# A change to a kernel

A Trainium2 kernel in raw Bass. Each change is traced through the code before it is run; then its result is given, and at the end why.

## The inputs

From the reference program:

~~~python
kernel_name = 'mk_metaformer_d2_conv_nhwc768_r4_fcccb0'
~~~

The reference program's inputs, by name, type and shape:

~~~text
x: float32 [8, 16, 16, 192]
L0_conv_qkv_w: float32 [576, 192]
L0_conv_qkv_b: float32 [576]
L0_conv_proj_w: float32 [192, 192]
L0_conv_proj_b: float32 [192]
L0_conv_rel_pos_h: float32 [27, 16]
L0_conv_rel_pos_w: float32 [27, 16]
L0_ffn_Wg: float32 [192, 8]
L0_ffn_bg: float32 [8]
L0_ffn_W1: float32 [8, 192, 768]
L0_ffn_b1: float32 [8, 768]
L0_ffn_W2: float32 [8, 768, 192]
L0_ffn_b2: float32 [8, 192]
L1_conv_qkv_w: float32 [144, 48]
L1_conv_proj_w: float32 [192, 192]
L1_conv_proj_b: float32 [192]
L1_ffn_gate_w: float32 [8, 192]
L1_ffn_w1: float32 [8, 192, 768]
L1_ffn_b1: float32 [8, 768]
L1_ffn_w2: float32 [8, 768, 192]
L1_ffn_b2: float32 [8, 192]
~~~

## The kernel

This version passes the check below. Parts that the changes do not touch are left out, as marked.

~~~python
from contextlib import ExitStack
import concourse.bass as bass
from concourse import mybir
F32 = mybir.dt.float32
F32R = mybir.dt.float32r
BF16 = mybir.dt.bfloat16
I32 = mybir.dt.int32
ALU = mybir.AluOpType
ACT = mybir.ActivationFunctionType
AX = mybir.AxisListType
P = 128
IMGS, SIDE, C = 8, 16, 192
PIX = SIDE * SIDE
T = IMGS * PIX
TILES = T // P
KC = 96
BLKS = 4
BT = T // BLKS
TPB = BT // P
NEG = -float(2 ** 30)
WS, NH, HD = 14, 12, 16
# ... lines 22 to 39 left out
DIL = (1, 2, 3)
GRP, GCH = 4, C // 4
SPU = 8
E, F, FT = 8, 768, 768 // P
SLOTS = 42
# ... lines 45 to 47 left out
def build(nc, a, out):
    ctx = ExitStack()
    with ctx:
# ... lines 51 to 61 left out
        qkvd = dram("qkvd", [SPU * 3 * len(DIL), GRP, HD, PIX])
        y1d = dram("y1d", [GRP * len(DIL) * SPU, PIX, HD])
        x_sb = sb("x_sb", [P, TILES, C])
        xnT = sb("xnT", [P, 4096])
        xnT_v = xnT[0:KC, :].rearrange("p (k t) -> p k t", k=2)
        xn = sb("xn", [P, 2, TPB, C])
# ... lines 68 to 72 left out
        wqkv1 = sb("wqkv1", [KC, 3, KC])
# ... lines 74 to 86 left out
        nm = sb("nm", [HC, 2, BT], F32R)
        gw = sb("gw", [P, 2, TILES])
        gidx = sb("gidx", [P, SLOTS], I32)
        sidx = sb("sidx", [P, SLOTS], I32)
        gcur = sb("gcur", [P, 3], I32)
        scur = sb("scur", [P, 3], I32)
        te = sb("te", [1, SLOTS], I32)
        rt = sb("rt", [P, 2816])
        cstb = sb("cstb", [P, 3 * P + 2 * 32 + SLOTS], BF16)
# ... lines 96 to 99 left out
        ps = ctx.enter_context(nc.psum_tensor("ps", [P, 8, 512], F32))
        at = 0
        CST, CST_AT = {}, {}
        for name, n in (("ident", 128), ("tri", 128), ("iot", 128), ("ones", 128), ("rev", E), ("lt", E * E),
                        ("ida", 32), ("idb", 32), ("iots", SLOTS), ("sel", KC)):
            CST[name], CST_AT[name] = cst[:, at:at + n], at
            at += n
        ident = CST["ident"]
        trib, iotb, onesb = (cstb[:, i * P:(i + 1) * P] for i in range(3))
        idab, idbb, iotsb = cstb[:, 384:416], cstb[:, 416:448], cstb[:, 448:448 + SLOTS]
        def ar(word, shape, parts=P):
            n = 1
            for s in shape:
                n *= s
            v = arena[0:parts, word:word + n]
            names = "abcd"[:len(shape)]
            if len(shape) > 1:
                v = v.rearrange(f"p ({' '.join(names)}) -> p {' '.join(names)}",
                                **{k: s for k, s in zip(names, shape)})
            return v
        def xt_(word, shape, parts=P):
            n = 1
            for s in shape:
                n *= s
            v = xnT[0:parts, word:word + n]
            names = "abcd"[:len(shape)]
            if len(shape) > 1:
                v = v.rearrange(f"p ({' '.join(names)}) -> p {' '.join(names)}",
                                **{k: s for k, s in zip(names, shape)})
            return v
        padf = ar(0, [NH, PADS])
        qT = ar(2880, [2, T], KC)
        pt = [ar(6976 + 2048 * i, [T]) for i in range(3)]
        rn = [ar(13120 + 2048 * i, [T]) for i in range(2)]
        cq = ar(20336, [BT])
        ck = ar(20336 + BT, [BT])
        kpz = ar(13120 + 1024, [PADS], KC)
        kps = ar(13120 + 1024 + PADS, [2, PADS], KC)
        relt = [ar(17216 + 1176 * i, [WS, HG * WS], KC) for i in range(2)]
        wqk0 = ar(19568, [2, 4, KC], KC)
        fq = [ar(1536 * i, [HC, BT]) for i in range(2)]
        fk = [ar(3072 + 1536 * i, [HC, BT]) for i in range(2)]
        v0 = ar(6144, [2, 5, VS])
        pa = [ar(13224 + 1144 * i, [2, 2 * WA]) for i in range(2)]
        pb = [ar(13224 + 1144 * i + 784, [3, NB]) for i in range(2)]
        osb = ar(15512, [BT])
        ot = ar(16536, [2, BT], KC)
        vpad = ar(17560, [2, VS])
        xp = ar(18976, [2, BT], KC)
        mxa = ar(20000, [2, 4, HC])
        mxb = ar(20024, [2, HC])
        w1s = ar(0, [E, 2, F], KC + 1)
        w2s = ar(E * W1C, [E, FT, C])
        xn2 = w2s[:, E - 2:E].rearrange("p e f c -> p (e f c)")[:, 0:2 * TPB * C]\
            .rearrange("p (u t c) -> p u t c", u=2, t=TPB)
        lg = rt[0:E, 976:976 + 2 * BT].rearrange("p (u n) -> p u n", u=2)
        wcur = [[xt_(F * r, [F], KC + 1), rt[0:KC + 1, F * r:F * (r + 1)]] for r in range(3)]
        hidT = xt_(3 * F, [FT, P])
        xgT = xt_(4 * F, [2, P], KC + 1)
        xg = [xt_(4 * F + 2 * P + C * r, [C]) for r in range(3)]
        ys = [xt_(4 * F + 2 * P + C * 3, [C])] + [rt[:, 3 * F + C * r:3 * F + C * (r + 1)] for r in range(2)]
        b2s = xn[:, :, :, :].rearrange("p u t c -> p (u t) c")
        yt = ar(0, [TILES, 2, C])
        q0 = qq[:, :].rearrange("p (c h n) -> p c h n", c=CPB, h=HC)
        k0 = kk[:, :].rearrange("p (c h n) -> p c h n", c=CPB, h=HC)
        S = {}
        def s_(name):
            if name not in S:
                S[name] = sem(name)
            return S[name]
# ... lines 170 to 172 left out
        def normed(n, b):
            return xn[:, b % 2] if b < 2 or n % 2 == 0 else xn2[:, b % 2]
        def ln_statistics(v, n, turn):
# ... lines 176 to 189 left out
            nc.vector.tensor_scalar(veps[:], mv[:, :, :, 1], LN_EPS[n], None, ALU.add).then_inc(s_("ln_eps"), 1)
        def ln_normalise(v, n, turn):
# ... lines 192 to 199 left out
            nc.vector.tensor_scalar(newton[:], newton[:], -0.5, 1.5, ALU.mult, ALU.add).then_inc(s_("ln_step"), 1)
# ... lines 201 to 214 left out
        def ln_transpose(pe, n, b, u):
            source = xn[:, u] if n % 2 == 0 else normed(n, b)
            pe.wait_ge(s_("xn_ready"), n * BLKS + b + 1)
            pe.wait_ge(s_("tp_free"), n * BLKS + b + 1)
# ... lines 219 to 223 left out
        def ln_tensor(pe, n):
            with pe.Fori(0, 2) as turn:
# ... lines 226 to 230 left out
        def ln_copy(act, n, b):
            act.wait_ge(s_("xn_free"), n * BLKS + b + 1 + 2)
            u = b % 2 * 2
            nc.scalar.activation(xnT_v[:, :, b * BT:(b + 1) * BT], ps[0:KC, u:u + 2, :], ACT.Copy)\
                .then_inc(s_("tp_free"), 1)
# ... lines 236 to 240 left out
        def xnT_at(n, b):
            return n * BLKS + b + 3
# ... lines 243 to 261 left out
        def peeled(eng, body):
            body(0, True, False)
            with eng.Fori(1, BLKS - 1) as blk:
                body(blk, False, False)
            body(BLKS - 1, False, True)
        def attn0_sync(sp):
            def load(blk, cc):
                f, g, hs = fq[cc % 2], fk[cc % 2], slice(cc * HC, (cc + 1) * HC)
                cols = bass.ds(blk * BT, BT)
                for r, lo, hi in ((0, 0, 32), (R_DUP, 0, HD), (R_REL2, 2 * HD, QROWS), (R_LO, 0, QROWS)):
                    sp.dma_start(f[r:r + hi - lo], qd[hs, lo:hi, cols].rearrange("h c n -> c h n"))\
                        .then_inc(s_(f"fq_in{cc % 2}"), 16)
                for r in (R_HI, R_DUP, R_LO):
                    sp.dma_start(g[r:r + HD], kd[hs, :, cols].rearrange("h c n -> c h n"))\
                        .then_inc(s_(f"fk_in{cc % 2}"), 16)
# ... lines 277 to 283 left out
            for c in range(CPB):
# ... lines 285 to 290 left out
                load(0, c)
            minus_max(2, 0)
            def body(blk, first, last):
                for cc in range(CPB):
# ... lines 295 to 297 left out
                    if not last:
                        sp.wait_ge(s_("q_lo"), chunk + 3)
                        sp.wait_ge(s_("k_lo"), chunk + 3)
                        load(blk + 1, cc)
            peeled(sp, body)
        def attn0_pool(pool):
            def window_order(blk, lows):
                pool.wait_ge(s_("k_lo"), lows)
                s = xnT_v[:, :, bass.ds(blk * BT, BT)].rearrange("p k (i y x) -> p k i y x", i=2, y=SIDE)
# ... lines 307 to 319 left out
            for b in range(BLKS):
                xs = x_sb[:, b * TPB:(b + 1) * TPB, :]
                nc.gpsimd.tensor_tensor(xs, xs, bp[0][:].unsqueeze(1).broadcast_to([P, TPB, C]), ALU.add)\
# ... lines 323 to 325 left out
            pool.wait_ge(s_("tp_free"), xnT_at(0, BLKS - 1))
# ... lines 327 to 342 left out
        def attn0_vector(v):
            def maxima(chunk, cc, j):
                v.wait_ge(s_("sm_done"), chunk * HC + j + 1)
                nc.vector.tensor_reduce(mxa[0:WAH, cc % 2, :, j],
                                        ps[0:WAH, SM_A:SM_A + 2, 0:2 * WA].rearrange("p i (q n) -> p i q n", q=2),
                                        AX.X, ALU.max)
                nc.vector.tensor_reduce(mxb[0:NB, cc % 2, j:j + 1], ps[0:NB, SM_B, 0:NB + PADS], AX.X, ALU.max)\
# ... lines 350 to 359 left out
            def values(n, g):
                v.wait_ge(s_("misc_full"), n + 1)
                bias = bv0[:].rearrange("p (g h c) -> p g h c", g=2, c=HD)
                for k in range(5):
# ... lines 364 to 366 left out
                    last = nc.vector.tensor_tensor(dst, src, bias[0:rows, g], ALU.add)
                last.then_inc(s_("misc_free"), 1)
            def reciprocals(group, part):
                v.wait_ge(s_("os_ready"), group + 1)
                sums = osb[KC:KC + HG, part * (BT // 2):(part + 1) * (BT // 2)]
                nc.vector.reciprocal(sums, sums).then_inc(s_("rc_ready"), 1)
            def normalise(n, group, g):
# ... lines 374 to 377 left out
                def cut(s):
                    rest = s[:, n0:BT].rearrange("p (i n) -> p i n", i=2)
# ... lines 380 to 385 left out
            def residual(n, blk, half):
                v.wait_ge(s_("misc_full"), n + 1)
                xs = x_sb[:, bass.ds(blk * TPB + 2 * half, 2), :]
                nc.vector.tensor_tensor(xs, xs, ps[:, MISC, 0:2 * C].rearrange("p (t c) -> p t c", t=2), ALU.add)\
# ... lines 390 to 453 left out
        def attn0_tensor(pe):
            mm = nc.tensor.matmul
            def scores_for_max(chunk, cc, j):
# ... lines 457 to 461 left out
                for i in range(2):
                    for c in range(2):
                        at = i * WA + c * WAH
                        mm(ps[0:WAH, SM_A + i, c * WA:(c + 1) * WA], q[:, at:at + WAH], k[:, i * WA:(i + 1) * WA],
                           start=True, stop=True)
                mm(ps[0:NB, SM_B, 0:NB], q[:, 2 * WA:BT], k[:, 2 * WA:BT], start=True, stop=True)
                mm(ps[0:NB, SM_B, NB:NB + PADS], q[:, 2 * WA:BT], p_, start=True, stop=True).then_inc(s_("sm_done"), 1)
            def scores(blk, cc, j):
# ... lines 470 to 474 left out
                for i in range(2):
                    for c in range(2):
                        at = i * WA + c * WAH
                        mm(ps[0:WAH, ST_A + i, c * WA:(c + 1) * WA], k[:, at:at + WAH], q[:, i * WA:(i + 1) * WA],
                           start=True, stop=True)
                rhs = q[:, 2 * WA:BT]
                mm(ps[0:NB, ST_B, 0:NB], k[:, 2 * WA:BT], rhs, start=True, stop=True)
                for c in range(2):
                    last = mm(ps[0:NB, ST_B, (c + 1) * NB:(c + 2) * NB], p_[:, c * NB:(c + 1) * NB], rhs,
                              start=True, stop=True)
                last.then_inc(s_("st_done"), 1)
            def values_product(blk, cc, j):
# ... lines 487 to 495 left out
                for i in range(2):
                    for c in range(2):
                        mm(ps[0:VW, PV, i * WA:(i + 1) * WA], v0[0:WAH, g, 2 * i + c, at],
                           x[0:WAH, i, c * WA:(c + 1) * WA], start=first, stop=False, skip_group_check=True)
                        first = False
                for c in range(3):
                    vs = v0[0:NB, g, 4, at] if c == 0 else vpad[0:NB, g, at]
                    last = mm(ps[0:VW, PV, 2 * WA:BT], vs, y[0:NB, c], start=False, stop=hh == HG - 1 and c == 2,
                              skip_group_check=True)
                last.then_inc(s_("pv_done"), 1)
            def transposed_maxima(n, chunk, cc):
# ... lines 507 to 511 left out
                nc.tensor.transpose(ps[0:HC, MISC, 2 * WA:BT], mxb[0:NB, cc % 2, :], ident[0:NB, 0:NB])\
                    .then_inc(s_("misc_full"), 1)
            def values(n, blk, g):
                pe.wait_ge(s_("misc_free"), n)
                pe.wait_ge(s_("xp_ready"), blk + 1)
                for k in range(5):
                    rows = NB if k == 4 else WAH
                    for kc in range(2):
                        last = mm(ps[0:rows, MISC, k * KC:(k + 1) * KC], xp[:, kc, k * WAH:k * WAH + rows],
                                  wv0[:, kc, g * KC:(g + 1) * KC], start=kc == 0, stop=kc == 1)
                last.then_inc(s_("misc_full"), 1)
            def spread_reciprocals(n, group):
                pe.wait_ge(s_("misc_free"), n)
                pe.wait_ge(s_("rc_ready"), 2 * (group + 1))
                mm(ps[0:KC, MISC, :], CST["sel"][KC:KC + HG, :], osb[KC:KC + HG], start=True, stop=True)\
                    .then_inc(s_("misc_full"), 1)
            def projection(n, half):
                pe.wait_ge(s_("misc_free"), n)
                for u in range(2):
                    at = (2 * half + u) * P
                    for k in range(2):
                        last = mm(ps[:, MISC, u * C:(u + 1) * C], ot[:, k, at:at + P], wp[0][:, k, :],
# ... lines 534 to 575 left out
        def attn0_scalar(act):
# ... lines 577 to 584 left out
            def round_q(blk, n):
                cc = n % CPB
                act.wait_ge(s_(f"fq_in{n % 2}"), (blk * 2 + n // 2 + 1) * 64)
                nc.scalar.activation(q0[0:R_ROUND, cc], fq[cc % 2][0:R_ROUND], ACT.Copy).then_inc(s_("q_rnd"), 1)
            def round_k(blk, n):
                cc = n % CPB
                act.wait_ge(s_(f"fk_in{n % 2}"), (blk * 2 + n // 2 + 1) * 48)
                nc.scalar.activation(k0[0:R_ROUND, cc], fk[cc % 2][0:R_ROUND], ACT.Copy).then_inc(s_("k_rnd"), 1)
            def unnormalised(group, last_read):
                act.wait_ge(s_("misc_free"), last_read + 1)
                act.wait_ge(s_("pv_done"), group * HG + HG + 1)
                nc.scalar.activation(osb[0:VW], ps[0:VW, PV, :], ACT.Copy).then_inc(s_("os_ready"), 1)
# ... lines 597 to 616 left out
        LOGITS, RANKS, TOTALS, TABLES, LG = 4, 5, 6, 7, 5
        DOWN, XT = 6, 7
        TRIPS = MT // 3
        COLS = 2 * TILES
        def tripled(eng, body):
            for r in range(3):
                body(0, r, r == 0, False)
            with eng.Fori(1, TRIPS - 1) as trip:
# ... lines 625 to 628 left out
        rowhot = xnT[:, 0:COLS * P // 2].bitcast(BF16).rearrange("p (c n) -> p c n", c=COLS)
        ids = xnT[:, 2048:2048 + COLS * SLOTS].bitcast(BF16).rearrange("p (c k s) -> p c k s", c=COLS, k=2)
        tilehot = xnT[:, 3392:3392 + COLS * SLOTS // 2].bitcast(BF16).rearrange("p (c s) -> p c s", c=COLS)
        rowb = smallb[:, 0:COLS]
        tileb = smallb[:, COLS:2 * COLS]
        def numbers(ops, k):
            return ops.tensor_tensor(ids[:, :, k], tilehot, (idab, idbb)[k].unsqueeze(2).broadcast_to([P, COLS, SLOTS]),
                                     ALU.mult)
        def moe_sync(sp, l):
            if l == 0:
                sp.wait_ge(s_("misc_free"), 10 * BLKS + 1)
            else:
                sp.wait_ge(s_("y1_out"), 16 * 4 * len(DIL))
# ... lines 642 to 657 left out
        def moe_vector(v, l):
# ... lines 659 to 674 left out
            scan = [tmp(COLS, E) for _ in range(2)]
            slot = tmp(COLS, E)
            counts, tiles, first_tile, base, end = (tmp(E) for _ in range(5))
            below = tmp(E, E)
            pos, row, tile_ = tmp(COLS), tmp(COLS), tmp(COLS)
            low, table, empty = tmp(SLOTS), tmp(SLOTS), tmp(SLOTS)
            over = tmp(SLOTS, E)
            hot_flat = hot.rearrange("p k t e -> p (k t) e")
            count = [l * ROUTE_STEPS[0]]
            def step(instruction):
                instruction.then_inc(s_("route"), 1)
                count[0] += 1
                v.wait_ge(s_("route"), count[0])
            def per_token(x):
                return x.unsqueeze(2).broadcast_to([P, TILES, E])
            def per_column(x):
                return x.unsqueeze(1).broadcast_to([P, COLS, E])
            rev = CST["rev"].unsqueeze(1).broadcast_to([P, TILES, E])
            ln_vector(v, 1 + 2 * l, (1,))
            v.wait_ge(s_("logits_mm"), (l + 1) * BLKS)
            step(vec.tensor_tensor(logits, ps[:, LOGITS, 0:TILES * E].rearrange("p (t e) -> p t e", e=E),
                                   bg[l][:].unsqueeze(1).broadcast_to([P, TILES, E]), ALU.add))
            for k, (src, value) in enumerate(((logits, top), (masked, second))):
                step(vec.tensor_reduce(value, src, AX.X, ALU.max))
                step(vec.tensor_tensor(place, src, per_token(value), ALU.is_equal))
                step(vec.tensor_tensor(place, place, rev, ALU.mult))
                step(vec.tensor_reduce(best, place, AX.X, ALU.max))
                step(vec.tensor_tensor(hot[:, k], place, per_token(best), ALU.is_equal))
                if k == 0:
                    vec.tensor_tensor(shifted, logits, per_token(top), ALU.subtract).then_inc(s_("shifted"), 1)
                    step(vec.scalar_tensor_tensor(masked, hot[:, 0], -1e30, logits, ALU.mult, ALU.add))
            vec.tensor_copy(hotb_v, hot_flat).then_inc(s_("hot_ready"), 1)
            v.wait_ge(s_("ranks_mm"), l + 1)
            totals = ps[:, TOTALS, 0:COLS * E].rearrange("p (c e) -> p c e", e=E)
            step(vec.tensor_copy(scan[0], totals))
            d, cur = 1, 0
            while d < COLS:
                vec.tensor_copy(scan[1 - cur][:, 0:d], scan[cur][:, 0:d])
                step(vec.tensor_tensor(scan[1 - cur][:, d:], scan[cur][:, d:], scan[cur][:, 0:COLS - d], ALU.add))
                d, cur = 2 * d, 1 - cur
            sums = scan[cur]
            step(vec.tensor_tensor(slot, sums, totals, ALU.subtract))
            step(vec.tensor_tensor(slot, slot, ps[:, RANKS, 0:COLS * E].rearrange("p (c e) -> p c e", e=E), ALU.add))
            step(vec.tensor_scalar(counts.bitcast(I32), sums[:, COLS - 1], float(P - 1), None, ALU.add))
            step(vec.tensor_scalar(counts.bitcast(I32), counts.bitcast(I32), 7, None, ALU.logical_shift_right))
            step(vec.tensor_copy(tiles, counts.bitcast(I32)))
            step(vec.tensor_tensor(below, CST["lt"].rearrange("p (a b) -> p a b", a=E),
                                   tiles.unsqueeze(1).broadcast_to([P, E, E]), ALU.mult))
            step(vec.tensor_reduce(first_tile, below, AX.X, ALU.add))
            vec.tensor_scalar(base, first_tile, float(P), None, ALU.mult)
            step(vec.tensor_tensor(end, first_tile, tiles, ALU.add))
# ... lines 726 to 736 stand in the diff
            vec.tensor_copy(tileb, tile_.bitcast(I32)).then_inc(s_("rows_ready"), 1)
            v.wait_ge(s_("rows_ready"), l + 1)
            vec.tensor_tensor(tilehot, iotsb.unsqueeze(1).broadcast_to([P, COLS, SLOTS]),
                              tileb.unsqueeze(2).broadcast_to([P, COLS, SLOTS]), ALU.is_equal)\
                .then_inc(s_("tilehot_ready"), 1)
            vec.tensor_tensor(rowhot, iotb.unsqueeze(1).broadcast_to([P, COLS, P]),
# ... lines 743 to 748 stand in the diff
            step(vec.tensor_scalar(empty, table, 0.0, 4.0 * T, ALU.is_equal, ALU.mult))
            vec.tensor_scalar(low.bitcast(I32), table, -1.0, 0.0, ALU.add, ALU.max)
            step(vec.tensor_scalar(table, table, -1.0, None, ALU.add))
            step(vec.tensor_tensor(sidx[:], table, empty, ALU.add))
            vec.memset(xgT[KC:KC + 1, 0], 1.0)
            step(vec.tensor_scalar(gidx[:], low.bitcast(I32), 1, None, ALU.logical_shift_right))
            vec.memset(credit[0:1, 7:8], 0.0).then_inc(s_("routed"), 1)
            v.wait_ge(s_("exp_gates"), l + 1)
            step(vec.tensor_reduce(total, ex, AX.X, ALU.add))
            step(vec.reciprocal(gw[:, 0], total))
            step(vec.tensor_tensor(place, ex, hot[:, 1], ALU.mult))
            step(vec.tensor_reduce(share, place, AX.X, ALU.add))
            step(vec.tensor_tensor(gw[:, 1], share, gw[:, 0], ALU.mult))
            if l == 1:
                step(vec.tensor_tensor(total, gw[:, 0], gw[:, 1], ALU.add))
                step(vec.tensor_scalar(total, total, 1e-9, None, ALU.add))
                step(vec.reciprocal(total, total))
                step(vec.tensor_tensor(gw[:], gw[:], total.unsqueeze(1).broadcast_to([P, 2, TILES]), ALU.mult))
# ... lines 767 to 772 left out
            def result(n, trip, r):
                e = v.value_load(te[0:1, bass.ds(n - n0, 1)], min_val=0, max_val=E - 1)
                v.wait_ge(s_("down_done"), n + 1)
                v.wait_ge(s_(f"scattered{r}"), (trip + l * TRIPS) * 16)
                vec.tensor_tensor(ys[r], ps[:, DOWN, 0:C], b2s[:, e, :], ALU.add).then_inc(s_("y_ready"), 1)
            def expert_weights(n, trip, r, wait=True):
                e = v.value_load(te[0:1, bass.ds(n - n0, 1)], min_val=0, max_val=E - 1)
# ... lines 780 to 798 left out
            for b in range(BLKS):
                v.wait_ge(s_(f"y_in{b}"), 16 * (l + 1))
                for k in range(2):
                    if k:
                        v.wait_ge(s_("first_added"), l * BLKS + b + 1)
                    for t in range(b * TPB, (b + 1) * TPB):
                        last = vec.scalar_tensor_tensor(x_sb[:, t], yt[:, t, k], gw[:, k, t:t + 1], x_sb[:, t],
                                                        ALU.mult, ALU.add)
# ... lines 807 to 810 left out
        def moe_tensor(pe, l):
            n0 = l * MT
            mm = nc.tensor.matmul
            for turn in range(2):
# ... lines 815 to 817 left out
                for b in blocks:
                    pe.wait_ge(s_("tp_free"), xnT_at(1 + 2 * l, b))
                    if turn:
                        pe.wait_ge(s_("lg_out"), l * BLKS + b - 1)
                    for k in range(2):
                        last = mm(ps[0:E, LG + b % 2, :], wg[l][:, k, :], xnT_v[:, k, b * BT:(b + 1) * BT],
                                  start=k == 0, stop=k == 1)
                    last.then_inc(s_("lg_mm"), 1)
                for b in blocks:
                    pe.wait_ge(s_("lg_out"), l * BLKS + b + 1)
                    for j in range(TPB):
                        t = b * TPB + j
                        last = nc.tensor.transpose(ps[:, LOGITS, t * E:(t + 1) * E], lg[:, b % 2, j * P:(j + 1) * P],
                                                   ident[0:E, 0:E])
                    last.then_inc(s_("logits_mm"), 1)
            pe.wait_ge(s_("hot_ready"), l + 1)
            flat = hotb_v.rearrange("p c e -> p (c e)")
            mm(ps[:, RANKS, 0:COLS * E], trib, flat, start=True, stop=True)
            mm(ps[:, TOTALS, 0:COLS * E], onesb, flat, start=True, stop=True).then_inc(s_("ranks_mm"), 1)
# ... lines 837 to 843 stand in the diff
                pe.wait_ge(s_("xgT_ready"), n)
                for k in range(2):
                    last = nc.tensor.transpose(ps[0:KC, XT, k * P:(k + 1) * P], xg[r][:, k * KC:(k + 1) * KC], ident)
                last.then_inc(s_("trx_done"), 1)
            def down(n):
                e = pe.value_load(te[0:1, bass.ds(n - n0, 1)], min_val=0, max_val=E - 1)
                pe.wait_ge(s_("hid_ready"), n + 1)
                pe.wait_ge(s_("y_ready"), n)
                for f in range(FT):
                    last = mm(ps[:, DOWN, 0:C], hidT[:, f, :], w2s[:, e, f, :], start=f == 0, stop=f == FT - 1)
                last.then_inc(s_("down_done"), 1)
            def body(trip, r, first, last_):
                n = n0 + trip * 3 + r
                pe.wait_ge(s_("xgT_ready"), n + 1)
                pe.wait_ge(s_("wcur_ready"), n + 1)
                for f in range(FT):
                    for k in range(2):
                        rows = KC + 1 - k
                        last = mm(ps[:, 2 * r + f // 4, f % 4 * P:(f % 4 + 1) * P],
# ... lines 863 to 869 left out
            pe.wait_ge(s_("te_ready"), l + 1)
# ... lines 871 to 873 left out
        def copy_logits(act, l, b):
# ... lines 875 to 877 left out
            nc.scalar.activation(lg[:, b % 2, :], ps[0:E, LG + b % 2, :], ACT.Copy).then_inc(s_("lg_out"), 1)
# ... lines 879 to 901 left out
        def moe_pool(pool, l):
            def held(kind, before):
                pool.wait_ge(s_(f"held{kind}"), before)
                nc.gpsimd.tensor_tensor(credit[0:1, 12 + kind:13 + kind], credit[0:1, 0:1], credit[0:1, 0:1], ALU.add)\
                    .then_inc(s_(f"held{kind}"), 1)
            def gather(n, r):
                nc.gpsimd.tensor_copy(gcur[:, r:r + 1], gidx[:, bass.ds(n - n0, 1)]).then_inc(s_("gcur_ready"), 1)
                pool.wait_ge(s_("gcur_ready"), n + 1)
                held(1, n)
                nc.gpsimd.indirect_dma_start(out=xg[r], out_offset=None, in_=xnd[l],
                                             in_offset=bass.IndirectOffsetOnAxis(ap=gcur[:, r:r + 1], axis=0))\
                    .then_inc(s_(f"gathered{r}"), 16)
            def scatter(n, r):
                pool.wait_ge(s_("y_ready"), n + 1)
                held(2, n)
                nc.gpsimd.tensor_copy(scur[:, r:r + 1], sidx[:, bass.ds(n - n0, 1)]).then_inc(s_("scur_ready"), 1)
                pool.wait_ge(s_("scur_ready"), n + 1)
                held(3, n)
                nc.gpsimd.indirect_dma_start(out=yd[l], out_offset=bass.IndirectOffsetOnAxis(ap=scur[:, r:r + 1], axis=0),
# ... lines 921 to 923 left out
            for b in range(BLKS):
                pool.wait_ge(s_("xn_ready"), (1 + 2 * l) * BLKS + b + 1)
                pool.dma_start(xnd[l][b * BT:(b + 1) * BT].rearrange("(t p) c -> p t c", p=P),
                               normed(1, b))\
                    .then_inc(s_(f"xn_kept{b % 2}"), 16)
            pool.wait_ge(s_("tilehot_ready"), l + 1)
            numbers(nc.gpsimd, 1).then_inc(s_("ids_pool"), 1)
            for u in range(2):
                pool.wait_ge(s_(f"xn_kept{u}"), 16 * 2 * (l + 1))
            pool.wait_ge(s_("routed"), l + 1)
            for r in range(3):
                gather(n0 + r, r)
            def body(trip, r, first, last):
                n = n0 + trip * 3 + r
                if not last:
                    pool.wait_ge(s_("trx_done"), n + 1)
                    held(0, n - l * 3)
                    gather(n + 3, r)
                if not first:
                    scatter(n - 1, (r - 1) % 3)
# ... lines 944 to 949 stand in the diff
        def halo(d):
            return QR + 2 * d
        def columns(d, dx):
            return max(0, -dx * d), SIDE - d * abs(dx)
        k1, v1 = [], []
        at1 = 0
        for views in (k1, v1):
            for d in DIL:
                views.append(ar(at1, [HD, halo(d), SIDE]))
                at1 += HD * halo(d) * SIDE
# ... lines 960 to 991 stand in the diff
                    edge = d if t else 0
                    for quarter in range(4):
                        lo = max(0, quarter * QR - edge)
                        hi = min(SIDE, (quarter + 1) * QR + edge)
                        row = lo - (quarter * QR - edge)
# ... lines 997 to 1002 stand in the diff
                    dst = y1d.rearrange("(g i b) (q n) c -> i q b g (n c)", i=3, b=SPU, q=4)[i, quarter]
                    sp.dma_start(dst, acc[i][quarter * 32:(quarter + 1) * 32]).then_inc(s_("y1_out"), 16)
            sp.wait_ge(s_("y1_out"), 16 * 12)
            flat = y1d.rearrange("s n c -> (s n c)").rearrange("(t p c) -> p t c", p=P, c=C)
            for b in range(BLKS):
                sp.dma_start(yl[:, b * TPB:(b + 1) * TPB], flat[:, b * TPB:(b + 1) * TPB])\
                    .then_inc(s_(f"yl_in{b}"), 16)
        def attn1_pool(pool):
            pool.wait_ge(s_("y_ready"), MT)
# ... lines 1012 to 1018 stand in the diff
                xs = x_sb[:, b * TPB:(b + 1) * TPB, :]
                nc.gpsimd.tensor_tensor(xs, xs, bp[1][:].unsqueeze(1).broadcast_to([P, TPB, C]), ALU.add)\
                    .then_inc(s_("x_bias"), 1)
            for i in range(3):
                pool_values(pool, i)
        def value_product(ops, i, n, to):
            (dy, dx), d = NEIGH[n], DIL[i]
            x0, w = columns(d, dx)
            o = to.rearrange("p (y x c) -> p y x c", c=HD, x=SIDE)[:, :, x0:x0 + w, :]
            weight = sc[i][:, n * QPIX:(n + 1) * QPIX].rearrange("p (y x) -> p y x", x=SIDE)[:, :, x0:x0 + w]
            val = v1[i][:, :, d + dy * d:d + dy * d + QR, x0 + dx * d:x0 + dx * d + w]
            return ops.tensor_tensor(o, val.rearrange("p c y x -> p y x c"),
                                     weight.unsqueeze(3).broadcast_to([P, QR, w, HD]), ALU.mult)
        def pool_values(pool, i):
            pool.wait_ge(s_("norm"), 3 * (i + 1))
            pool.wait_ge(s_(f"v_in{i}"), 4 * 16)
            for n in range(NN):
                m = i * NN + n
                if i < 2:
                    if m >= 2:
                        pool.wait_ge(s_("pv_sum"), m - 1)
                    value_product(nc.gpsimd, i, n, prod[2 + m % 2]).then_inc(s_("pv_pool"), 1)
                elif n % 3 == 2:
                    pool.wait_ge(s_("pv_sum"), 2 * NN + n // 3 * 2)
                    value_product(nc.gpsimd, i, n, prod[3]).then_inc(s_("pv_pool"), 1)
        def vector_values(v):
            v.wait_ge(s_("v_in2"), 4 * 16)
            for col in range(3):
                to = prod[0 if col % 2 == 0 else 2]
# ... lines 1048 to 1050 left out
                value_product(nc.vector, 2, 3 * col, to).then_inc(s_("pair"), 1)
                value_product(nc.vector, 2, 3 * col + 1, prod[1]).then_inc(s_("pair"), 1)
                v.wait_ge(s_("pair"), 2 * col + 2)
                x0, w = columns(DIL[2], NEIGH[3 * col][1])
                a_, b_ = (t.rearrange("p (y x) -> p y x", y=QR)[:, :, x0 * HD:(x0 + w) * HD] for t in (to, prod[1]))
                nc.vector.tensor_tensor(a_, a_, b_, ALU.add).then_inc(s_("pv_vector"), 1)
        def attn1_vector(v):
            def product(i, n):
                d, (dy, dx) = DIL[i], NEIGH[n]
                x0, w = columns(d, dx)
                o = prod[n % 2].rearrange("p (c y x) -> p c y x", c=HD, x=SIDE)[:, :, :, x0:x0 + w]
# ... lines 1062 to 1065 left out
            def channel_sum(i, n):
                x0, w = columns(DIL[i], NEIGH[n][1])
                src = prod[n % 2].rearrange("p (c y x) -> p y x c", c=HD, x=SIDE)[:, :, x0:x0 + w, :]
                o = sc[i][:, n * QPIX:(n + 1) * QPIX].rearrange("p (y x) -> p y x", x=SIDE)[:, :, x0:x0 + w]
                v.wait_ge(s_("qk_prod"), i * NN + n + 1)
                nc.vector.tensor_reduce(o, src, AX.X, ALU.add).then_inc(s_("qk_sum"), 1)
            def by_neighbour(s):
                return s.rearrange("p (n x) -> p n x", n=NN)
            def scores(i):
# ... lines 1075 to 1081 left out
                nc.vector.tensor_reduce(mx1, sc[i].rearrange("p (n x) -> p x n", n=NN), AX.X, ALU.max)\
                    .then_inc(s_("soft"), 1)
                v.wait_ge(s_("soft"), i + 1)
                nc.vector.tensor_tensor(by_neighbour(sc[i]), by_neighbour(sc[i]),
                                        mx1.unsqueeze(1).broadcast_to([P, NN, QPIX]), ALU.subtract)\
                    .then_inc(s_("sc_ready"), 1)
            def weights(i):
                v.wait_ge(s_("ex_ready"), i + 1)
                nc.vector.tensor_reduce(sm1[i], sc[i].rearrange("p (n x) -> p x n", n=NN), AX.X, ALU.add)\
# ... lines 1091 to 1094 left out
                nc.vector.tensor_tensor(by_neighbour(sc[i]), by_neighbour(sc[i]),
                                        sm1[i].unsqueeze(1).broadcast_to([P, NN, QPIX]), ALU.mult)\
                    .then_inc(s_("norm"), 1)
                v.wait_ge(s_("norm"), 3 * i + 3)
            nc.vector.memset(rt[:, 0:3 * NN * QPIX], 0.0).then_inc(s_("sc_zero"), 1)
            v.wait_ge(s_("sc_zero"), 1)
            for i in range(3):
                scores(i)
                weights(i)
            vector_values(v)
            v.wait_ge(s_("x_bias"), 2 * BLKS)
            for b in range(BLKS):
                v.wait_ge(s_("proj1_mm"), b + 1)
                xs = x_sb[:, b * TPB:(b + 1) * TPB, :].rearrange("p (h t) c -> p h t c", h=2)
                u = b % 2 * 2
                nc.vector.tensor_tensor(xs, xs, ps[:, u:u + 2, 0:2 * C].rearrange("p h (t c) -> p h t c", t=2), ALU.add)\
                    .then_inc(s_("proj1_out"), 1)
                if b % 2:
                    v.wait_ge(s_("proj1_out"), b + 1)
                    if b == 1:
# ... lines 1115 to 1128 stand in the diff
                    src = source.rearrange("p (h y n) -> p h y n", h=2, y=2)[:, half, :, x0 * HD:(x0 + w) * HD]
                    dst = ps[:, i % 2 * 2 + half, :].rearrange("p (y n) -> p y n", y=2)[:, :, x0 * HD:(x0 + w) * HD]
                    last = nc.tensor.matmul(dst, ident, src, start=first, stop=last_, skip_group_check=True)
                last.then_inc(s_("pv_sum"), 1)
            for i in range(2):
                for n, (dy, dx) in enumerate(NEIGH):
                    m = i * NN + n
                    pe.wait_ge(s_("pv_pool"), m + 1)
                    add_product(i, dx, prod[2 + m % 2], n == 0, n == NN - 1)
            pe.wait_ge(s_("acc_ready"), 1)
            for col in range(3):
                dx = NEIGH[3 * col][1]
                pe.wait_ge(s_("pv_vector"), col + 1)
                add_product(2, dx, prod[0 if col % 2 == 0 else 2], col == 0, False)
                pe.wait_ge(s_("pv_pool"), 2 * NN + col + 1)
                add_product(2, dx, prod[3], False, col == 2)
            def transpose(b):
                pe.wait_ge(s_(f"yl_in{b}"), 16)
                if b >= 2:
# ... lines 1148 to 1150 left out
                        last = nc.tensor.transpose(ps[0:KC, 4 + b % 2 * 2 + k, j * P:(j + 1) * P],
                                                   yl[:, b * TPB + j, k * KC:(k + 1) * KC], ident)
                last.then_inc(s_("yl_mm"), 1)
            def project(b):
                pe.wait_ge(s_("yT_ready"), b + 1)
                pe.wait_ge(s_("acc_ready"), 3)
                if b >= 2:
                    pe.wait_ge(s_("proj1_out"), b - 1)
                for j in range(TPB):
                    for k in range(2):
                        last = nc.tensor.matmul(ps[:, b % 2 * 2 + j // 2, j % 2 * C:(j % 2 + 1) * C],
                                                yT[b % 2][:, k, j * P:(j + 1) * P], wp[1][:, k, :],
                                                start=k == 0, stop=k == 1)
                last.then_inc(s_("proj1_mm"), 1)
            for b in range(BLKS + 1):
                if b < BLKS:
                    transpose(b)
                if b:
                    project(b - 1)
# ... lines 1170 to 1183 stand in the diff
                if i:
                    value_sums(act, i - 1)
            value_sums(act, 2)
            for b in range(BLKS):
                act.wait_ge(s_("yl_mm"), b + 1)
                if b >= 2:
                    act.wait_ge(s_("proj1_mm"), b - 1)
                u = 4 + b % 2 * 2
                nc.scalar.activation(yT[b % 2], ps[0:KC, u:u + 2, :], ACT.Copy).then_inc(s_("yT_ready"), 1)
        def value_sums(act, i):
            act.wait_ge(s_("pv_sum"), (i + 1) * NN if i < 2 else 2 * NN + 6)
            u = i % 2 * 2
            nc.scalar.activation(acc[i].rearrange("p (h n) -> p h n", h=2), ps[:, u:u + 2, :], ACT.Copy)\
                .then_inc(s_("acc_ready"), 1)
        @block.sync
        def _(sp):
            sp.dma_start(cq[KC:R_MAX + 1], a["cq"][KC:R_MAX + 1]).then_inc(s_("cqk_in"), 16)
            sp.dma_start(ck, a["ck"]).then_inc(s_("cqk_in"), 16)
            for b in range(BLKS):
# ... lines 1203 to 1208 left out
            sp.dma_start(padf, a["cpad"].unsqueeze(1).broadcast_to([P, NH, PADS])).then_inc(s_("padf_in"), 16)
            for i, name in enumerate(("relh", "relw")):
                sp.dma_start(relt[i], a[name]).then_inc(s_("rel_in"), 16)
            small = [(wv0, "wv0"), (bv0, "bv0"), (wqkv1, "wqkv1")]
# ... lines 1213 to 1244 left out
            for b in range(BLKS):
                sp.wait_ge(s_("combined"), BLKS + b + 1)
                sp.dma_start(out[b * BT:(b + 1) * BT].rearrange("(t p) c -> p t c", p=P),
# ... lines 1248 to 1250 left out
        def _(v):
# ... lines 1252 to 1254 left out
            nc.vector.tensor_copy(cstb[:, 3 * P:], cst[:, at:at + 64 + SLOTS]).then_inc(s_("bf_cst"), 1)
# ... lines 1256 to 1258 left out
            for g in range(2):
                nc.vector.tensor_scalar(kps[:, g, :], kpz, bqk0[:, 2 + g:3 + g], HD ** -0.5, ALU.add, ALU.mult)\
                    .then_inc(s_("kps_ready"), 1)
            ln_vector(v, 0)
            with v.Fori(0, BLKS) as b:
                for g in range(2):
                    v.wait_ge(s_("k_mm"), b * 2 + g + 1)
                    src = ps[0:KC, 6 + g, :].rearrange("p (i y x) -> p i y x", i=2, y=SIDE)
                    blk = pt[g][0:KC, bass.ds(b * BT, BT)]
                    n0 = 2 * WA
                    outs = (blk[:, 0:n0].rearrange("p (i y x) -> p i y x", i=2, x=WS),
                            blk[:, n0:BT].rearrange("p (i n) -> p i n", i=2)[:, :, 0:NBD]
                            .rearrange("p i (y x) -> p i y x", x=SIDE - WS),
                            blk[:, n0:BT].rearrange("p (i n) -> p i n", i=2)[:, :, NBD:NB1]
                            .rearrange("p i (y x) -> p i y x", x=WS))
                    ins = (src[:, :, 0:WS, 0:WS], src[:, :, :, WS:SIDE], src[:, :, WS:SIDE, 0:WS])
                    for o, i in zip(outs, ins):
                        last = nc.vector.tensor_scalar(o, i, bqk0[:, 2 + g:3 + g], HD ** -0.5, ALU.add, ALU.mult)
# ... lines 1277 to 1295 left out
        def _(pe):
# ... lines 1297 to 1299 left out
            with pe.Fori(0, BLKS) as b:
                pe.wait_ge(s_("tp_free"), b + 3)
                for m in range(4):
                    pe.wait_ge(s_("q_ready" if m < 2 else "k_free"), b * 2 + m % 2 + 1)
                    for k in range(2):
                        last = nc.tensor.matmul(ps[0:KC, 4 + m, :], wqk0[:, k, m, :],
                                                xnT_v[:, k, bass.ds(b * BT, BT)], start=k == 0, stop=k == 1)
# ... lines 1307 to 1325 left out
        def _(act):
            act.wait_ge(s_("cqk_in"), 32)
            for dst, src in ((q0, cq), (k0, ck)):
                nc.scalar.activation(dst[KC:R_MAX + 1].rearrange("p c h n -> p (c h) n"),
                                     src[KC:R_MAX + 1].unsqueeze(1).broadcast_to([R_MAX + 1 - KC, NH, BT]),
                                     ACT.Copy).then_inc(s_("rows_set"), 1)
            ln_scalar(act, 0)
            with act.Fori(0, BLKS) as b:
                for g in range(2):
                    act.wait_ge(s_("q_mm"), b * 2 + g + 1)
                    nc.scalar.activation(qT[:, g, bass.ds(b * BT, BT)], ps[0:KC, 4 + g, :], ACT.Identity,
# ... lines 1337 to 1339 left out
            nc.scalar.activation(pk[0:R_MAX + 1], padf[0:R_MAX + 1], ACT.Copy).then_inc(s_("pk_hi"), 1)
            for n in range(16):
# ... lines 1342 to 1353 left out
                nc.scalar.activation(d[:, 4 * quarter:4 * quarter + 4], s, ACT.Copy).then_inc(s_("rel_out"), 1)
            act.wait_ge(s_("staged"), 4)
            for u in range(2):
                nc.scalar.activation(fk[u][0:R_ROUND], ck[0:R_ROUND].unsqueeze(1).broadcast_to([R_ROUND, HC, BT]),
                                     ACT.Copy).then_inc(s_("fk_rows"), 1)
# ... lines 1359 to 1363 left out
        def _(pool):
            for k, (name, n) in enumerate((("xn_free", 2), ("tp_free", 2), ("q_ready", 2),
                                           ("k_free", 2), ("pv_done", 1), ("qkv_staged", 2),
# ... lines 1367 to 1372 left out
INPUTS = ["x", "cst", "wqk0", "bqk0", "cq", "ck", "cpad", "relh", "relw", "wv0", "bv0", "wqkv1", "wp0", "bp0", "wg0", "bg0",
          "wp1", "bp1", "wg1", "bg1", "w1_0", "w2_0", "b2_0", "w1_1", "w2_1", "b2_1"]
def layout(i):
# ... lines 1376 to 1380 left out
    def rows(b):
        return np.ascontiguousarray(np.broadcast_to(b.reshape(1, -1), (P, b.size)))
# ... lines 1383 to 1398 left out
    o["wqkv1"] = wd.reshape(KC, 3, KC)
    o["wg0"], o["bg0"] = halves(i["L0_ffn_Wg"]), rows(i["L0_ffn_bg"])
    o["wg1"], o["bg1"] = halves(i["L1_ffn_gate_w"].T), np.zeros((P, E), f)
    for l, n in enumerate((("L0_ffn_W1", "L0_ffn_b1", "L0_ffn_W2", "L0_ffn_b2"),
# ... lines 1403 to 1409 left out
    y, x = np.divmod(np.arange(PIX), SIDE)
# ... lines 1411 to 1415 left out
    hot = np.zeros((2 * WS, BT), f)
    hot[(y % WS)[tok], np.arange(BT)] = 1
    hot[WS + (x % WS)[tok], np.arange(BT)] = 1
# ... lines 1419 to 1422 left out
    cq, ck, cp = np.zeros((P, BT), f), np.zeros((P, BT), f), np.zeros((P, PADS), f)
    key_rows(ck, hot)
    py, px = np.divmod(np.arange(WA), WS)
# ... lines 1426 to 1439 left out
    p, e, s = np.arange(P), np.arange(E), np.arange(SLOTS)
    token = np.arange(TILES)[None, :] * P + p[:, None]
    ids = np.stack([2 * token + k + 1 for k in range(2)], 1).reshape(P, -1)
    sel = np.zeros((P, KC), f)
    sel[KC + np.arange(KC) // HD, np.arange(KC)] = 1
    o["cst"] = np.concatenate([
        np.eye(P), p[:, None] < p[None, :], np.tile(p, (P, 1)), np.ones((P, P)), np.tile(E - e, (P, 1)),
        np.tile((e[None, :] < e[:, None]).reshape(-1), (P, 1)), ids // 64, ids % 64, np.tile(s, (P, 1)), sel], 1).astype(f)
# ... lines 1448 to 1460 left out
~~~

## The check

Each version is built for the chip and then run in the instruction-level simulator with its race detector on. The run must end, and the outputs must be finite and agree with the reference within bounds. A version can fail by a data race, a semaphore race, a deadlock, NaN or inf, wrong values, a read of memory that it has not written, or a refusal by the build. The simulator fills memory that was never written with NaN and refuses most reads of bytes that still belong to an earlier tile.

## Change 1, to the kernel above

~~~diff
--- before.py
+++ after.py
@@ -726,11 +726,7 @@
             step(vec.tensor_tensor(slot, slot, per_column(base), ALU.add))
             step(vec.tensor_tensor(slot, slot, hot_flat, ALU.mult))
             step(vec.tensor_reduce(pos, slot, AX.X, ALU.add))
-            vec.tensor_copy(row.bitcast(I32), pos)
-            step(vec.tensor_tensor(over[0:1], CST["iots"][0:1].unsqueeze(2).broadcast_to([1, SLOTS, E]),
-                                   end[0:1].unsqueeze(1).broadcast_to([1, SLOTS, E]), ALU.is_ge))
-            step(vec.tensor_reduce(low[0:1], over[0:1], AX.X, ALU.add))
-            vec.tensor_scalar(te[:], low[0:1], float(E - 1), None, ALU.min).then_inc(s_("te_ready"), 1)
+            step(vec.tensor_copy(row.bitcast(I32), pos))
             vec.tensor_scalar(tile_.bitcast(I32), row.bitcast(I32), 7, None, ALU.logical_shift_right)
             step(vec.tensor_scalar(pos.bitcast(I32), row.bitcast(I32), P - 1, None, ALU.bitwise_and))
             vec.tensor_copy(rowb, pos.bitcast(I32))
@@ -743,6 +739,10 @@
                               rowb.unsqueeze(2).broadcast_to([P, COLS, P]), ALU.is_equal)
             v.wait_ge(s_("tilehot_ready"), l + 1)
             numbers(vec, 0).then_inc(s_("ids_ready"), 1)
+            step(vec.tensor_tensor(over[0:1], CST["iots"][0:1].unsqueeze(2).broadcast_to([1, SLOTS, E]),
+                                   end[0:1].unsqueeze(1).broadcast_to([1, SLOTS, E]), ALU.is_ge))
+            step(vec.tensor_reduce(low[0:1], over[0:1], AX.X, ALU.add))
+            vec.tensor_scalar(te[:], low[0:1], float(E - 1), None, ALU.min).then_inc(s_("te_ready"), 1)
             v.wait_ge(s_("tables_mm"), l + 1)
             step(vec.tensor_copy(low, ps[:, TABLES, SLOTS:2 * SLOTS]))
             step(vec.scalar_tensor_tensor(table, ps[:, TABLES, 0:SLOTS], 64.0, low, ALU.mult, ALU.add))
@@ -837,7 +837,8 @@
             pe.wait_ge(s_("ids_ready"), l + 1)
             pe.wait_ge(s_("ids_pool"), l + 1)
             for c in range(COLS):
-                last = mm(ps[:, TABLES, 0:2 * SLOTS], rowhot[:, c], ids[:, c].rearrange("p k s -> p (k s)"), start=c == 0, stop=c == COLS - 1)
+                last = mm(ps[:, TABLES, 0:2 * SLOTS], rowhot[:, c], ids[:, c].rearrange("p k s -> p (k s)"),
+                          start=c == 0, stop=c == COLS - 1)
             last.then_inc(s_("tables_mm"), 1)
             def gathered(n, trip, r):
                 pe.wait_ge(s_(f"gathered{r}"), (trip + 1 + l * TRIPS) * 16)
@@ -944,6 +945,8 @@
             tripled(pool, body)
             scatter(n0 + MT - 1, 2)
         QR = SIDE // 4
+        SLOTS1 = 10
+        QKV_STEPS = 24
         QPIX = QR * SIDE
         NEIGH = [(dy, dx) for dx in (0, -1, 1) for dy in (-1, 0, 1)]
         NN = len(NEIGH)
@@ -960,32 +963,32 @@
         halos = at1
         q1 = [ar(at1 + i * HD * QPIX, [HD, QR, SIDE]) for i in range(3)]
         at1 += 3 * HD * QPIX
-        stage = [ar(at1 + u * 6 * BT, [2, 3, BT], KC) for u in range(2)]
+        stage = ar(at1, [SLOTS1, 2, PIX], KC)
         acc = [ar(at1 + i * QPIX * HD, [QPIX * HD]) for i in range(3)]
-        prod = [xt_(u * HD * QPIX, [HD * QPIX]) for u in range(4)]
+        prod = [xn[:, :, :, :].rearrange("p u t c -> p (u t c)")[:, 0:HD * QPIX], ar(at1 + SLOTS1 * BT, [HD * QPIX]),
+                xt_(2 * HD * QPIX, [HD * QPIX]), xt_(3 * HD * QPIX, [HD * QPIX])]
         yl = xt_(0, [TILES, C])
         sc = [rt[:, i * NN * QPIX:(i + 1) * NN * QPIX] for i in range(3)]
         mx1 = rt[:, 3 * NN * QPIX:3 * NN * QPIX + QPIX]
         sm1 = [rt[:, 3 * NN * QPIX + (1 + i) * QPIX:3 * NN * QPIX + (2 + i) * QPIX] for i in range(3)]
         yT = [rt[0:KC, u * 2 * BT:(u + 1) * 2 * BT].rearrange("p (k n) -> p k n", k=2) for u in range(2)]
-        QKV_DMAS = (8, 4)
-        def store_qkv(eng, pool):
-            for g in range(GRP):
-                for u in range(6):
-                    for i in range(2):
-                        if (i == 1 and u % 3 != 2) != pool:
-                            continue
-                        n = i * 36 + u * 6
-                        eng.wait_ge(s_("qkv_staged"), g * 6 + u + 3)
-                        eng.dma_start(qkvd[n:n + 6, g], stage[g % 2][:, u // 3, u % 3, i * PIX:(i + 1) * PIX])\
-                            .then_inc(s_(f"qkv_out{int(pool)}{g % 2}"), 16)
+        def store_qkv(eng, pool, phase):
+            for t in range(phase * 8, phase * 8 + 8):
+                image, u, pair = t // 12, t % 12 // 2, t % 2
+                for g in range(2):
+                    if ((2 * t + g) % 3 == 2) != pool:
+                        continue
+                    n = image * 36 + u * 6
+                    eng.wait_ge(s_("qkv_staged"), t + 3)
+                    eng.dma_start(qkvd[n:n + 6, 2 * pair + g], stage[:, t % SLOTS1, g])\
+                        .then_inc(s_(f"qkv_out{int(pool)}{phase}"), 16)
+        def wait_for_qkv(eng, phase):
+            by_pool = sum(k % 3 == 2 for k in range(phase * 16, phase * 16 + 16))
+            eng.wait_ge(s_(f"qkv_out0{phase}"), 16 * (16 - by_pool))
+            eng.wait_ge(s_(f"qkv_out1{phase}"), 16 * by_pool)
         def attn1_sync(sp):
-            store_qkv(sp, False)
-            for i in range(2):
-                for u in range(2):
-                    sp.wait_ge(s_(f"qkv_out{i}{u}"), QKV_DMAS[i] * GRP // 2 * 16)
-            sp.wait_ge(s_("halo_zero"), 2)
-            for i, d in enumerate(DIL):
+            def load(i):
+                d = DIL[i]
                 for t, name, dst in ((0, "qk", q1), (1, "qk", k1), (2, "v", v1)):
                     n = (i * 3 + t) * SPU
                     src = qkvd[n:n + SPU].rearrange("b g c x -> (b g) c x")
@@ -997,6 +1000,15 @@
                         to = dst[i][quarter * 32:(quarter + 1) * 32, :, row:row + hi - lo, :]
                         sp.dma_start(to.rearrange("p c y x -> p c (y x)"), src[:, :, lo * SIDE:hi * SIDE])\
                             .then_inc(s_(f"{name}_in{i}"), 16)
+            store_qkv(sp, False, 0)
+            store_qkv(sp, False, 1)
+            sp.wait_ge(s_("halo_zero"), 2)
+            wait_for_qkv(sp, 0)
+            load(0)
+            store_qkv(sp, False, 2)
+            for i in (1, 2):
+                wait_for_qkv(sp, i)
+                load(i)
             for i in range(3):
                 sp.wait_ge(s_("acc_ready"), i + 1)
                 for quarter in range(4):
@@ -1012,7 +1024,8 @@
             nc.gpsimd.memset(ar(halos // 2, [halos // 2]), 0.0).then_inc(s_("halo_zero"), 1)
             pool.wait_ge(s_("combined"), BLKS)
             nc.gpsimd.memset(ar(0, [halos // 2]), 0.0).then_inc(s_("halo_zero"), 1)
-            store_qkv(pool, True)
+            for phase in range(3):
+                store_qkv(pool, True, phase)
             pool.wait_ge(s_("halo_zero"), 2)
             pool.wait_ge(s_("xn_ready"), 3 * BLKS)
             for b in range(BLKS):
@@ -1115,14 +1128,16 @@
                         ln_vector(v, 3, (0,))
         def attn1_tensor(pe):
             ln_tensor(pe, 2)
-            with pe.Fori(0, GRP) as g:
-                pe.wait_ge(s_("tp_free"), xnT_at(2, g))
+            with pe.Fori(0, 2) as image:
                 for u in range(6):
-                    jj, m = u // 3, u % 3
-                    pe.wait_ge(s_("qkv_staged"), g * 6 + u + 1)
-                    bank = 4 + u % 2
-                    nc.tensor.matmul(ps[0:KC, bank, :], wqkv1[:, m, :], xnT_v[:, jj, bass.ds(g * BT, BT)],
-                                     start=True, stop=True).then_inc(s_("qkv_mm"), 1)
+                    for pair in range(2):
+                        pe.wait_ge(s_("tp_free"), xnT_at(2, 2 * pair + 1))
+                        pe.wait_ge(s_("qkv_staged"), image * 12 + u * 2 + pair + 1)
+                        for g in range(2):
+                            last = nc.tensor.matmul(ps[0:KC, 4 + pair, g * PIX:(g + 1) * PIX], wqkv1[:, u % 3, :],
+                                                    xnT_v[:, u // 3, bass.ds((2 * pair + g) * BT + image * PIX, PIX)],
+                                                    start=True, stop=True)
+                        last.then_inc(s_("qkv_mm"), 1)
             def add_product(i, dx, source, first, last_):
                 x0, w = columns(DIL[i], dx)
                 for half in range(2):
@@ -1170,14 +1185,13 @@
             pe.wait_ge(s_("proj1_out"), BLKS)
         def attn1_scalar(act):
             ln_scalar(act, 2)
-            for g in range(GRP):
-                if g >= 2:
-                    for i in range(2):
-                        act.wait_ge(s_(f"qkv_out{i}{g % 2}"), QKV_DMAS[i] * (g // 2) * 16)
-                for t in range(6):
-                    act.wait_ge(s_("qkv_mm"), g * 6 + t + 1)
-                    nc.scalar.activation(stage[g % 2][:, t // 3, t % 3, :], ps[0:KC, 4 + t % 2, :], ACT.Copy)\
-                        .then_inc(s_("qkv_staged"), 1)
+            for t in range(QKV_STEPS):
+                if t in (SLOTS1, SLOTS1 + 8):
+                    wait_for_qkv(act, 0 if t == SLOTS1 else 1)
+                act.wait_ge(s_("qkv_mm"), t + 1)
+                nc.scalar.activation(stage[:, t % SLOTS1].rearrange("p g n -> p (g n)"), ps[0:KC, 4 + t % 2, :], ACT.Copy)\
+                    .then_inc(s_("qkv_staged"), 1)
+            wait_for_qkv(act, 2)
             for i in range(3):
                 act.wait_ge(s_("sc_ready"), i + 1)
                 nc.scalar.activation(sc[i], sc[i], ACT.Exp, scale=HD ** -0.5).then_inc(s_("ex_ready"), 1)
~~~

### Trace

1. The hunks.
- H1, H2: the `over`/`low[0:1]`/`te` block moves behind `numbers(vec, 0)`; the `row` copy becomes a `step`, one more `route` increment.
- H3: a line break only.
- H4: `SLOTS1 = 10`, `QKV_STEPS = 24`.
- H5: `stage` is [96, 10, 2, 256]; `prod[0]` moves into `xn`, `prod[1]` into the arena; `qkv_out{pool}{phase}` replaces four semaphores by six.
- H6, H7: stores go in three phases on SP and Pool; `load(0)` comes before phase 2.
- H8: PE loops over image, `u`, `pair`; bank `4 + pair`, two column halves.
- H9: ACT makes 24 copies; `wait_for_qkv` at t = 10, 18 and the end.

2. H1, H2. `tile_` reads `row` after the new step's `route` wait. `end` was stepped earlier and is not rewritten in the printed lines. `te` reads `low[0:1]` after the reduce's step.
Can `tensor_copy(low, ps[:, TABLES, ...])` overwrite `low` before `te` has read it? `tables_mm` does not order them, since PE waits on `te_ready` only after those matmuls. Both run on VectorE. The Trainium skill, "VectorE: DVE Perf Modes", states that the next op starts after the pipe flush and warns that this does not protect a read after a write. Here the read comes first, so the inputs are consumed before the copy writes.
`te_ready` depends on no PE work after `ranks_mm`, so no cycle forms.
The step count of layer 0 grows by one, and layer 1 starts from `l * ROUTE_STEPS[0]`. The line that sets `ROUTE_STEPS[0]` is left out.

3. Index mapping. PE step t = image·12 + u·2 + pair; the store decodes `t // 12, t % 12 // 2, t % 2`, the same triple. Old code: `qkvd[i*36 + u*6 : +6, g]` held block g, image i, weight `u % 3`, half `u // 3`.
- t = 0, g = 1: columns 512..767, block 1 image 0, to `qkvd[0:6, 1]`.
- t = 13 (image 1, u 0, pair 1), g = 0: columns 1280..1535, block 2 image 1, to `qkvd[36:42, 2]`.
- t = 23, g = 1: columns 1792..2047, the end of `xnT_v`, to `qkvd[66:72, 3]`.
The source is [96, 256] against [6, 16, 256], as the old slice was. The mapping agrees.

4. Phases against loads. `load(i)` reads rows 24i..24i+23, all groups. Phase 0 (t 0..7) is image 0, u 0..3: rows 0..23. Phase 1 is rows 24..35 and 36..47. Phase 2 is rows 48..71. With k = 2t + g, Pool takes k = 2, 5, 8, 11, 14 (5), then 17..29 (5), then 32..47 (6). `wait_for_qkv` asks 176/80, 176/80, 160/96. Each is the final total of its own semaphore, so no other set of increments meets it. Every load follows its phase's wait.

5. PSUM banks 4 and 5. `qkv_staged` starts with 2 credits. PE at step t waits for t + 1, so t − 1 copies are done, steps 0..t−2. At t = 2 that is the copy of step 0, the last reader of bank 4; at t = 23 the copy of step 21, bank 5. ACT waits `qkv_mm` ≥ t + 1, raised by the g = 1 matmul. The Trainium skill, "PSUM — Partial Sum Buffer", states that matmuls complete in program order and that `first_mm` clears bits, not data. The g = 0 half therefore survives the second `start=True`, and nothing accumulates. `tp_free` ≥ 12 covers blocks 0, 1 and ≥ 14 covers blocks 2, 3 (2 credits + 8 + b + 1).

6. Stage slots. A store waits t + 3, which is copy t done. Steps 10..17 reuse slots 0..7, read by phase 0, waited at t = 10. Steps 18, 19 reuse slots 8, 9 (t = 8, 9), and 20..23 reuse slots 0..3 (t = 10..13); all are in phase 1, waited at t = 18. `acc` lies over slots 0..5 and ACT writes it after `wait_for_qkv(act, 2)`.
Is there a cycle? Phase 0 needs copies 0..7, made before t = 10. Phase 1 needs copies 8..15, made before t = 18, and SP issues it with no other wait. SP's phase 2 follows `halo_zero` ≥ 2, raised by Pool before its stores. All waits can be met.

7. Arena words. `halos` = 2·256·(6+8+10) = 12288; `q1` ends at 15360; `stage` is 15360..20480; `prod[1]` is 20480..21504, where the old stage (6144 words) ended. No growth. `load(0)` writes only below 13312, clear of `stage`, after `halo_zero` ≥ 2.
`prod[1]` shares bytes with `w2s` and with `xn2` (19200..20736, if `W1C` is 2·768; its line is left out). Layer 0's `down` matmuls finish before `y_ready` reaches MT, which Pool waits for ahead of `halo_zero`. `prod[1]`'s last reader raises `pv_vector`; PE waits for it, then `pv_sum` → `acc_ready` → `y1_out` ≥ 192, which `moe_sync` waits for at l = 1. `xn2` is written for blocks 2, 3 in `moe_vector`, after VectorE has passed `proj1_mm`. Both ends are ordered.

8. `prod[0]` in `xn` (1024 of 1536 words). Can VectorE write it while PE still transposes `xn` for norm 2? The waits inside `product` are left out; it reads `q1`, `k1`, whose `qk_in0` follows `load(0)`. That chain is phase 0 → copy of t = 1 → `qkv_mm` → `tp_free` ≥ 14 → `ln_copy` of block 3, which reads the last transposes. So landed `q1[0]` implies `xn` is free. Later `ln_vector(v, 3, (0,))` rewrites `xn` after `proj1_mm` ≥ 2; `project` waits `acc_ready` ≥ 3, behind every `add_product` that read `prod[0]`. `channel_sum` and `add_product` read only the `x0:x0 + w` columns just written.

9. `prod[2]`, `prod[3]` stay at `xnT` words 2048..4095, the k = 1 half that PE reads until t = 23 (u = 5). `scores(0)` now overlaps those matmuls but touches only `prod[n % 2]`, outside `xnT`. Pool first writes `prod[2]` in `pool_values(0)`. Its own last store, k = 47, waited `qkv_staged` ≥ 26, so all 24 steps are done. `norm` ≥ 3 also needs `ex_ready`, behind `wait_for_qkv(act, 2)`. `yl` lands after `y1_out`. No overlap in time remains.

10. Legality. Matmul outputs are 256 fp32 columns inside one bank; ACT copies 512 columns PSUM to SBUF; Pool touches no PSUM; no DMA casts. Two more semaphores are used; the total cannot be formed from the printed lines.

11. Weighing. No printed line gives a fault. The riskiest new access is VectorE's early write of `prod[0]` into `xn`, closed by `pe.wait_ge(s_("tp_free"), xnT_at(2, 2 * pair + 1))` through phase 0 and `wait_for_qkv(sp, 0)`. Next are Pool's write of `prod[2]`, closed by `eng.wait_ge(s_("qkv_staged"), t + 3)` at t = 23, and the same-engine overwrite of `low`. The open point is the unprinted `ROUTE_STEPS[0]`: a fixed number there would leave layer 1's `route` waits one short and give a race. On the printed lines the version is expected to pass.

Verdict before the run: it passes the check (chance of passing: 77 in 100).

### Result

The version failed with a data race.

~~~text
RaceCondition: Single-core race (core 0)
WRITE(rt) without proper synchronization with prior op READ(rt) which is DVE instruction #466, but this WRITE is only synchronized with DVE instructions through #465.
Prior Instruction I-1244 : DVE TensorScalarPtr wait:S[route]>=33 out=[dt.int32@te_set:[[42, 1], [1, 42]]] in=[dt.float32@rt_set+1944:[[2816, 1], [1, 42]], 7] op0=AluOpType.min reverse0=False op1=AluOpType.bypass reverse1=False apply_transpose=False is_tensor_scalar_addr=False is_scalar_tensor_tensor=False is_tensor_tensor_scan=False negate_second_output=False  update:S[te_ready]++1
Current Instruction I-1246 : DVE TensorCopy wait:S[tables_mm]>=1 out=[dt.float32@rt_set+1944:[[2816, 128], [1, 42]]] in=[dt.float32@ps_set+3626:[[4096, 128], [1, 42]]]  update:S[route]++1
~~~

## Trying a fix

Step 2 of the trace reached this pair and cleared it by engine order. DVE #466, I-1244, reads `low[0:1]` at `rt` offset 1944; I-1246 overwrites it after `tables_mm` >= 1 alone, synchronised through #465. A repair must wait for `te_ready` >= `l + 1`, which #466 itself raises; no step count changes.

~~~diff
--- before.py
+++ after.py
@@ -744,4 +744,5 @@
             step(vec.tensor_reduce(low[0:1], over[0:1], AX.X, ALU.add))
             vec.tensor_scalar(te[:], low[0:1], float(E - 1), None, ALU.min).then_inc(s_("te_ready"), 1)
+            v.wait_ge(s_("te_ready"), l + 1)
             v.wait_ge(s_("tables_mm"), l + 1)
             step(vec.tensor_copy(low, ps[:, TABLES, SLOTS:2 * SLOTS]))
~~~

The copy into `low` now follows completion of the `te` instruction in both layers. That instruction raises `te_ready` earlier on VectorE and waits for no table matmul, so no cycle forms, and neither a semaphore nor a `route` step is added. The remaining risk is a fault this one hid: `ROUTE_STEPS[0]` is unprinted, and the moved buffers and phased stores rest partly on left-out waits. The printed orders favour a pass. Chance of passing: 85 in 100.

The patched version passed the check.

The run confirms that waiting for `te_ready` >= `l + 1` before the copy into `low` removes the race and that no further fault shows in the check; the patched version was not run on a chip. The patch cures the fault and keeps every line of the change. The try's "must" is too strict: any wait before the copy that covers #466, or a later VectorE compute instruction behind it, would order the pair. It gives up only the unordered start of that copy behind the `te` instruction. The read and overwrite of `table` further down could take the same kind of wait.

## Why change 1 failed

A wait orders an overwrite behind a read only if what it waits for comes after the read is complete, such as the completion of the reader, or of a later compute instruction of the reader's engine. The message shows this rule applied between two instructions of one engine.

Before the change, `step(vec.tensor_scalar(pos.bitcast(I32), ...))` followed the `te` line, and its `route` wait covered a later VectorE instruction. The move left that wait behind.

The check does not flag every such pair: `vec.tensor_scalar(low.bitcast(I32), table, -1.0, 0.0, ALU.add, ALU.max)` reads `table`, and the next line overwrites it with no wait between, in the passing versions too. That pair names the same elements, while the `te` line reads one partition and the copy writes 128; whether this is the difference is not shown.

Harm on a chip is not settled. The Trainium skill, "VectorE: DVE Perf Modes", measures stale data for a read after a write, which is the other order.

The trace in hindsight. Step 2 asked the right question and found that "`tables_mm` does not order them". It then closed with "Here the read comes first, so the inputs are consumed before the copy writes." That took issue order on one engine as enough between a read and a later overwrite. The cited page calls the flush a start-to-start gap, not a fence for data, and adds that an instruction that is not held starts earlier.

The printed code showed the gap: the `te` line is not a `step`, and no VectorE wait on `te_ready` stands between it and the copy into `low`. In the old place a `step` stood between it and the overwrite; in the new place the next `step` is the overwrite itself.

Step 11 said "No printed line gives a fault", which is false for the same reason. It listed the overwrite of `low` without a closing line and ranked `ROUTE_STEPS[0]` as the open point. The patched version keeps the extra step and passes, so that step is not a fault in the check.

To carry over. When an instruction in raw Bass is moved, find the next instruction, on its own engine or another, that overwrites its inputs. Name the semaphore wait or explicit drain between them that covers the moved instruction or, if that is a compute instruction, a later compute instruction of its engine, because a wait that used to follow it does not move with it.
